# A change to a kernel

A Trainium2 kernel in raw Bass. Each change is traced through the code before it is run; then its result is given, and at the end why.

## The inputs

The reference program's inputs, by name, type and shape:

~~~text
x: float32 [4, 256, 256]
ctx_512: float32 [4, 256, 64]
L0_attn_q_kernel: float32 [256, 2048]
L0_attn_k_kernel: float32 [256, 512]
L0_attn_v_kernel: float32 [256, 512]
L0_attn_out_kernel: float32 [2048, 256]
L0_xattn_W_k: float32 [64, 64]
L0_xattn_b_k: float32 [64]
L0_xattn_ln_gamma: float32 [256]
L0_xattn_ln_beta: float32 [256]
L0_ffn_gate_w: float32 [256, 64]
L0_ffn_bias: float32 [64]
L0_ffn_w_gate: float32 [64, 256, 96]
L0_ffn_w_up: float32 [64, 256, 96]
L0_ffn_w_down: float32 [64, 96, 256]
L0_ffn_ws_gate: float32 [256, 96]
L0_ffn_ws_up: float32 [256, 96]
L0_ffn_ws_down: float32 [96, 256]
L1_attn_Wq: float32 [256, 1536]
L1_attn_Wk: float32 [256, 1536]
L1_attn_Wv: float32 [256, 384]
L1_attn_Wb: float32 [256, 12]
L1_attn_Wa: float32 [256, 12]
L1_attn_Wg: float32 [256, 384]
L1_attn_Wo: float32 [384, 256]
L1_attn_conv_wq: float32 [1536, 4]
L1_attn_conv_wk: float32 [1536, 4]
L1_attn_conv_wv: float32 [384, 4]
L1_attn_A_log: float32 [12]
L1_attn_dt_bias: float32 [12]
L1_attn_norm_w: float32 [32]
L1_xattn_Wq: float32 [2048, 256]
L1_xattn_w_kc_q: float32 [16, 128, 192]
L1_xattn_w_kc_kv: float32 [16, 128, 64]
L1_xattn_W_qr: float32 [16, 192, 64]
L1_xattn_W_kr: float32 [16, 64, 64]
L1_xattn_Wo: float32 [256, 2048]
L1_ffn_sim_matrix: float32 [256, 16]
L1_ffn_gates: float32 [16]
L1_ffn_q_proj: float32 [16, 256, 128]
L1_ffn_k_proj: float32 [16, 256, 128]
L1_ffn_v_proj: float32 [16, 256, 128]
L1_ffn_o_proj: float32 [16, 128, 256]
~~~

## The kernel

This version passes the check below. Parts that the changes do not touch are left out, as marked.

~~~python
from contextlib import ExitStack
import numpy as np
import concourse.bass as bass
from concourse import mybir
F32 = mybir.dt.float32
I32 = mybir.dt.int32
U32 = mybir.dt.uint32
ALU = mybir.AluOpType
ACT = mybir.ActivationFunctionType
AX = mybir.AxisListType.X
ds = bass.ds
P = 128
BATCH, SEQ, DIM, CTX = 4, 256, 256, 64
TOKENS = BATCH * SEQ
TILES = TOKENS // P
KC = DIM // P
LN_EPS = 1e-5
A_HEADS, A_KV, A_HD, A_WINDOW, A_CAP = 16, 4, 128, 128, 50.0
A_G = A_HEADS // A_KV
M_E, M_K, M_F, M_GROUPS, M_KG, M_SCALE = 64, 6, 96, 8, 4, 2.5
M_CAP = 2 * (2 * 128 * M_K // M_E)
D_H, D_K, D_V, D_CONV = 12, 128, 32, 4
X_H, X_K, X_CQ, X_R = 16, 128, 192, 64
X_HALF = X_CQ // 2
F_E, F_H = 16, 128
def constants():
    f = np.float32
# ... lines 28 to 46 stand in the diff
    def pair_table(dim):
        iv = (f(1.0) / np.power(f(10000.0), (np.arange(0, dim, 2, dtype=f) / f(dim)))).astype(f)
        a = (np.arange(SEQ, dtype=f)[:, None] * iv[None, :]).astype(f)
        return np.repeat(a, 2, axis=1).T
    big = pair_table(X_CQ)
    low, high = np.r_[0:X_HALF, 0:32], np.r_[X_HALF:X_CQ, X_HALF:P]
    parts["x_cos0"], parts["x_sin0"] = np.cos(big[low]), -np.sin(big[low])
    parts["x_cos1"], parts["x_sin1"] = np.cos(big[high]), np.sin(big[high])
    parts["x_cos2"] = np.cos(big[np.r_[32:X_HALF, P:X_CQ]])
    parts["x_sin2"] = np.concatenate([np.sin(big[P:X_CQ]), -np.sin(big[32:X_HALF])], 0)
    small = pair_table(CTX)
    parts["k_cos"] = np.concatenate([np.cos(small)] * 2, 0)
    swapped = np.concatenate([np.sin(small[CTX // 2:]), -np.sin(small[:CTX // 2])], 0)
    parts["k_sin"] = np.concatenate([swapped] * 2, 0)
    parts["f_mask"] = np.where(np.arange(SEQ)[None, :] - P <= row, 0.0, -1e30)
    at, off = {}, 0
    for k, v in parts.items():
        at[k] = (off, v.shape[1])
        off += v.shape[1]
    return np.concatenate([np.asarray(v, f) for v in parts.values()], 1), at
class Env:
    def __init__(self, nc, ctx, at):
        self.nc, self.at = nc, at
        self.x = ctx.enter_context(nc.sbuf_tensor("x", [P, TILES, DIM], F32))
        self.xT = ctx.enter_context(nc.sbuf_tensor("xT", [P, KC, TOKENS], F32))
        self.const = ctx.enter_context(nc.sbuf_tensor("const", [P, sum(n for _, n in at.values())], F32))
    def c(self, name):
        off, n = self.at[name]
        return self.const[:, off:off + n]
CREDIT = 8
def done(i, per, n):
    return i * per + (CREDIT + n)
def credit(engine, *steps):
    for s in steps:
        engine.sem_inc(s, CREDIT)
def tools(nc, ctx, tag):
    own = []
    def clear():
        nc.clear_and_free_semaphores(own)
        nc.all_engine_barrier()
    ctx.callback(clear)
    def sb(name, shape, dt=F32):
        return ctx.enter_context(nc.sbuf_tensor(f"{tag}_{name}", shape, dt))
    def ps(name, shape, dt=F32):
        return ctx.enter_context(nc.psum_tensor(f"{tag}_{name}", shape, dt))
    def sem(name):
# ... lines 93 to 185 stand in the diff
                        pe.matmul(lg[:, u % 2, 0:SEQ], qkT[:, 0, o:o + P], qkT[:, 1 + i, o:o + SEQ], start=True, stop=True)
                        pe.matmul(lg[:, u % 2, SEQ:SEQ + P], qkT[:, 0, o + P:o + SEQ], qkT[:, 1 + i, o + P:o + SEQ], start=True, stop=True).then_inc(logits_done, 1)
                    def weighted(u):
                        b, i = divmod(u, A_G)
                        pe.wait_ge(mask_done, done(g, UN, u + 1))
                        pe.wait_ge(normed, done(g, UN, u - 1))
                        if u == 0:
                            pe.wait_ge(v_copied, done(g, 2, 2))
                        pe.matmul(pv[:, u % 2, 0:A_HD + 1], masked[:, u % 3, 0:P], v[:, 2 * b, :], start=True, stop=True)
                        pe.matmul(pv[:, u % 2, SEQ:SEQ + A_HD + 1], masked[:, u % 3, P:SEQ], v[:, 2 * b, :], start=True, stop=False)
                        pe.matmul(pv[:, u % 2, SEQ:SEQ + A_HD + 1], masked[:, u % 3, SEQ:SEQ + P], v[:, 2 * b + 1, :], start=False, stop=True).then_inc(weighted_done, 1)
                    def turn(j):
# ... lines 198 to 233 stand in the diff
                        dve.tensor_copy(v[:, 4 * h:4 * h + 4, 0:A_HD], pj[:, h, :].rearrange("p (j n) -> p j n", n=P)).then_inc(v_copied, 1)
                    for u in range(UN):
                        tiles = pv[:, u % 2, :].rearrange("p (n c) -> p n c", n=2)
# ... lines 237 to 255 stand in the diff
                        pool.wait_ge(weighted_done, done(g, UN, u - 2))
# ... lines 257 to 263 stand in the diff
                    act.wait_ge(capped_done, done(g, UN, u + 1))
                    act.wait_ge(mask_done, done(g, UN, u - 1))
# ... lines 266 to 280 stand in the diff
    with ExitStack() as ctx:
        sb, ps, sem = tools(nc, ctx, "xc")
        ctx_sb, w_sb, b_sb = sb("ctx", [CTX, TOKENS]), sb("w", [CTX, CTX]), sb("b", [CTX, 1])
        g_sb, be_sb = sb("g", [P, DIM]), sb("be", [P, DIM])
        kvT, kv, oT = sb("kvT", [CTX, TOKENS]), sb("kv", [P, TILES, CTX]), sb("oT", [CTX, TOKENS])
        half = sb("half", [P, TILES])
        stats, mv, var, rstd = ([sb(f"{n}{j}", shape) for j in range(3)] for n, shape in
                                (("stats", [P, TILES, 6]), ("mv", [P, TILES, 2]), ("var", [P, TILES]), ("rstd", [P, TILES])))
        shift = sb("shift", [P, TILES])
        n1, n2, n3, e = sb("n1", [P, RING, DIM]), sb("n2", [P, RING, DIM]), sb("n3", [P, RING, DIM]), sb("e", [P, RING, DIM])
        mx, total, rec = sb("mx", [P, TILES]), sb("total", [P, TILES]), sb("rec", [P, TILES])
        kp, kt, tp = ps("kp", [P, 2, 512]), ps("kt", [P, 2, 512]), ps("tp", [P, 4, 512])
# ... lines 293 to 296 left out
        tile_ready, turned, o_done, o_copied, sim_done, shift_done = (
            sem(n) for n in ("tile_ready", "turned", "o_done", "o_copied", "sim_done", "shift_done"))
        copied = [sem("copied0"), sem("copied1")]
        centered, scaled, shifted, max_done, exp_done, rec_done, added = (
            sem(n) for n in ("centered", "scaled", "shifted", "max_done", "exp_done", "rec_done", "added"))
        tile2_ready, turned2, copied2 = sem("tile2_ready"), sem("turned2"), sem("copied2")
        sim = lambda t: tp[:, t // 2, DIM * (t % 2):DIM * (t % 2) + DIM]
        with nc.Block() as block:
            @block.sync
            def _(sp):
                sp.dma_start(ctx_sb[:], ctxT).then_inc(kv_loaded, 16)
                sp.dma_start(w_sb[:], wkT).then_inc(kv_loaded, 16)
                sp.dma_start(b_sb[:], bk.rearrange("(d o) -> d o", o=1)).then_inc(kv_loaded, 16)
                sp.dma_start(g_sb[:], gamma.rearrange("(o d) -> o d", o=1).to_broadcast([P, DIM])).then_inc(affine_loaded, 16)
                sp.dma_start(be_sb[:], beta.rearrange("(o d) -> o d", o=1).to_broadcast([P, DIM])).then_inc(affine_loaded, 16)
                ew.prefetch(sp)
            @block.tensor
            def _(pe):
# ... lines 315 to 318 left out
                for t in range(TILES):
                    mm = pe.transpose(kt[:, 0, CTX * t:CTX * t + CTX], kvT[:, P * t:P * t + P], env.c("ident")[0:CTX, 0:CTX])
                mm.then_inc(kv_turned, 1)
                def turn(ready, bank, done_sem, th, kc):
                    for j in range(4):
                        t = 4 * th + j
                        pe.wait_ge(ready, t + 1)
                        mm = pe.transpose(bank[:, P * j:P * j + P], env.x[:, t, P * kc:P * kc + P], env.c("ident"))
                    mm.then_inc(done_sem, 1)
                def attend(c):
                    pe.wait_ge(copied[c], 2)
                    for b in range(2 * c, 2 * c + 2):
                        for k in range(KC):
                            mm = pe.matmul(kp[0:CTX, c, SEQ * (b % 2):SEQ * (b % 2) + SEQ], kv[:, 2 * b + k, :], env.xT[:, k, SEQ * b:SEQ * b + SEQ], start=(k == 0), stop=(k == KC - 1))
                    mm.then_inc(o_done, 1)
                def similar(c):
                    pe.wait_ge(o_copied, c + 1)
                    pe.wait_ge(copied[0], 2)
                    pe.wait_ge(copied[1], 2)
# ... lines 338 to 342 left out
                for th in range(2):
                    for kc in range(KC):
# ... lines 345 to 354 left out
            def _(act):
                act.wait_ge(kv_loaded, 48)
                for c in range(2):
                    act.wait_ge(kv_done, c + 1)
                    act.activation(kvT[:, 512 * c:512 * c + 512], kp[0:CTX, c, :], ACT.Identity, bias=b_sb[:, 0:1]).then_inc(biased, 1)
                act.wait_ge(kv_turned, 1)
                act.copy(kv[:], kt[:, 0, :].rearrange("p (t d) -> p t d", d=CTX)).then_inc(kv_copied, 1)
                for th in range(2):
                    act.wait_ge(turned, 2 * th + 2)
                    act.copy(env.xT[:, 1, 512 * th:512 * th + 512], tp[:, 2 * th + 1, :]).then_inc(copied[th], 1)
                def center(t):
                    act.wait_ge(shift_done, t // H + 1)
                    if t >= RING:
                        act.wait_ge(scaled, t - RING + 1)
                    act.activation(n1[:, t % RING, :], sim(t), ACT.Identity, bias=shift[:, t:t + 1], scale=rstd[1][:, t:t + 1]).then_inc(centered, 1)
                def power(t):
                    act.wait_ge(max_done, t + 1)
                    if t >= RING:
                        act.wait_ge(added, t - RING + 1)
                    act.activation(e[:, t % RING, :], n3[:, t % RING, :], ACT.Exp, bias=mx[:, t:t + 1], accum_out=total[:, t:t + 1]).then_inc(exp_done, 1)
                for i in range(TILES + 3):
                    if i < TILES:
                        center(i)
                    if i >= 3:
                        power(i - 3)
                act.wait_ge(o_done, 2)
                for th in range(2):
                    act.wait_ge(turned2, 2 * th + 2)
                    act.copy(env.xT[:, 1, 512 * th:512 * th + 512], (kp, kt)[th][:, 1, :]).then_inc(copied2, 1)
                view = ew.x_rows.rearrange("(t p) c -> p t c", p=P)
                for n in range(2):
                    act.wait_ge(tile2_ready, H * n + H)
                    act.dma_start(view[:, H * n:H * n + H, :], env.x[:, H * n:H * n + H, :]).then_inc(ew.kept, 16)
            @block.vector
            def _(dve):
# ... lines 390 to 407 left out
                for th in range(2):
                    dve.wait_ge(turned, 2 * th + 1)
                    dve.tensor_copy(env.xT[:, 0, 512 * th:512 * th + 512], tp[:, 2 * th, :]).then_inc(copied[th], 1)
# ... lines 411 to 424 left out
                def finish(t):
                    dve.wait_ge(exp_done, t + 1)
                    dve.reciprocal(rec[:, t:t + 1], total[:, t:t + 1]).then_inc(rec_done, 1)
                    dve.wait_ge(rec_done, t + 1)
                    dve.scalar_tensor_tensor(env.x[:, t, :], e[:, t % RING, :], rec[:, t:t + 1], env.x[:, t, :], ALU.mult, ALU.add).then_inc(added, 1)
                for i in range(TILES + 3):
# ... lines 431 to 434 left out
                    if i >= 3:
                        dve.wait_ge(added, i - 2)
# ... lines 437 to 444 left out
                dve.tensor_copy(env.xT[:, 0, 0:512], kp[:, 0, :]).then_inc(copied2, 1)
# ... lines 446 to 448 left out
                dve.tensor_copy(env.xT[:, 0, 512:1024], kt[:, 0, :]).then_inc(copied2, 1)
            @block.gpsimd
            def _(pool):
                def root(j, c):
                    pool.wait_ge(var_done[j], c + 1)
                    pool.tensor_tensor(rstd[j][:, H * c:H * c + H], var[j][:, H * c:H * c + H], half[:, H * c:H * c + H], ALU.pow).then_inc(rstd_done[j], 1)
                pool.memset(half[:], -0.5).then_inc(half_done, 1)
                ew.clear_source(pool)
                pool.wait_ge(half_done, 1)
                root(0, 0)
                root(0, 1)
                pool.wait_ge(affine_loaded, 32)
                root(1, 0)
                root(1, 1)
                for t in range(TILES):
                    pool.wait_ge(centered, t + 1)
                    pool.tensor_tensor(n2[:, t % RING, :], n1[:, t % RING, :], g_sb[:], ALU.mult).then_inc(scaled, 1)
                    pool.wait_ge(scaled, t + 1)
                    if t >= RING:
                        pool.wait_ge(exp_done, t - RING + 1)
                    pool.tensor_tensor(n3[:, t % RING, :], n2[:, t % RING, :], be_sb[:], ALU.add).then_inc(shifted, 1)
                    if t == TILES - 2:
                        root(2, 0)
                root(2, 1)
# ... lines 473 to 481 left out
class Experts:
    def __init__(self, nc, ctx, a, x_rows, placed):
        sb, _, sem = tools(nc, ctx, "mw")
# ... lines 485 to 487 left out
        self.rows = sb("rows", [P, M_TILES, DIM])
# ... lines 489 to 502 left out
    def clear_source(self, pool):
        pool.memset(self.rows[:, 0:M_K, :], 0.0).then_inc(self.cleared, 1)
    def prefetch(self, sp):
# ... lines 506 to 512 left out
        for t in range(TILES):
            sp.dma_start(self.placed[P * t:P * t + P, 0:M_K * DIM], self.rows[:, 0:M_K, :].rearrange("p k c -> p (k c)")).then_inc(self.filled, 16)
# ... lines 515 to 517 left out
def routed_experts(nc, env, ew, first):
    G, GE, NG = M_GROUPS, M_E // M_GROUPS, M_GROUPS4
    A, B = slice(0, M_CAP), slice(M_PAD, M_PAIR)
    with ExitStack() as ctx:
        sb, ps, sem = tools(nc, ctx, "me")
# ... lines 523 to 536 left out
        picked, wk = sb("picked", [P, M_K, TILES, M_E]), sb("wk", [P, M_K, TILES])
# ... lines 538 to 541 left out
        op, hp, tp, ht = ps("op", [P, 2, 512]), ps("hp", [P, 2, 512]), ps("tp", [P, 2, 512]), ps("ht", [P, 2, 512])
# ... lines 543 to 547 left out
        x_turned, xs_copied, hidden, silu_done, prod_done, prod_turned, prod_copied, heads_done, tails_done, heads_kept, tails_kept = (
            sem(n) for n in ("x_turned", "xs_copied", "hidden", "silu_done", "prod_done", "prod_turned", "prod_copied", "heads_done", "tails_done", "heads_kept", "tails_kept"))
        scattered, got_loaded, summed, s_down, s_added = sem("scattered"), [sem(f"got_loaded{r}") for r in range(M_GOT)], sem("summed"), sem("s_down"), sem("s_added")
        spent = xsT[:].rearrange("p n k e s -> p (n k e s)")
        weighted = spent[:, 0:4 * DIM].rearrange("p (n k c) -> p n k c", k=2, c=DIM)
        first_two = spent[:, 4 * DIM:6 * DIM].rearrange("p (n c) -> p n c", c=DIM)
        stats, mv, var, rstd, half = sb("stats", [P, TILES, 6]), sb("mv", [P, TILES, 2]), sb("var", [P, TILES]), sb("rstd", [P, TILES]), sb("half", [P, TILES])
        w_ready, w_scaled, two_added, complete, stats_done, aggr_done, var_done, half_done, rstd_done, tile_ready, turned, copied = (
            sem(n) for n in ("w_ready", "w_scaled", "two_added", "complete", "stats_done", "aggr_done", "var_done", "half_done", "rstd_done", "tile_ready", "turned", "copied"))
        got = ew.rows[:].rearrange("p n c -> p (n c)")
        keysT = hp[0:M_E, :, :].rearrange("p a b -> p (a b)")
        with nc.Block() as block:
            @block.sync
            def _(sp):
                for g in range(M_RING, NG):
                    sp.wait_ge(hidden, g - M_RING + 1)
                    ew.load_gate_up(sp, g)
                    sp.wait_ge(tails_done, (g - M_RING) // 2 + 1)
                    ew.load_down(sp, g)
                sp.wait_ge(scattered, 16 * M_TILES)
                for t in range(TILES):
                    r = t % M_GOT
                    if t >= M_GOT:
                        sp.wait_ge(summed, 4 * (t - M_GOT + 1))
                        sp.wait_ge(w_scaled, 2 * (t - M_GOT + 1))
                    sp.dma_start(got[:, M_K * DIM * r:M_K * DIM * (r + 1)], ew.placed[P * t:P * t + P, 0:M_K * DIM]).then_inc(got_loaded[r], 16)
                first.prefetch(sp)
            @block.tensor
            def _(pe):
# ... lines 577 to 594 left out
                def turn(b):
                    pe.wait_ge(gathered[b], 48)
                    if b == 0:
                        pe.wait_ge(s_silu, 2)
                    else:
                        pe.wait_ge(xs_copied, 2 * b)
                    for k in range(KC):
                        for u in range(2):
                            mm = pe.transpose(tp[:, 0, 2 * P * k + P * u:2 * P * k + P * u + P], ew.rows[:, 3 * b + u, k:DIM:KC], env.c("ident"))
                    mm.then_inc(x_turned, 1)
                    for k in range(KC):
                        mm = pe.transpose(tp[:, 1, P * k:P * k + P], ew.rows[:, 3 * b + 2, k:DIM:KC], env.c("ident"))
                    mm.then_inc(x_turned, 1)
# ... lines 608 to 664 left out
                for n in range(4):
                    bank = (tp, ht)[n // 2]
# ... lines 667 to 679 left out
            def _(act):
# ... lines 681 to 717 left out
            def _(dve):
# ... lines 719 to 832 left out
                H = TILES // 2
# ... lines 834 to 869 left out
            def _(pool):
# ... lines 871 to 898 left out
                def root(c):
                    pool.wait_ge(var_done, c + 1)
                    at = slice(TILES // 2 * c, TILES // 2 * c + TILES // 2)
# ... lines 902 to 910 left out
D_N = D_H * D_V
G_, B_, GAM_, END_ = range(4)
class DeltaFirst:
    def __init__(self, nc, ctx, a):
        sb, _, sem = tools(nc, ctx, "df")
# ... lines 916 to 918 left out
        self.w_loaded, self.ab_loaded, self.log_loaded, self.conv_loaded = (sem(n) for n in ("w_loaded", "ab_loaded", "log_loaded", "conv_loaded"))
# ... lines 920 to 929 left out
def delta_attention(nc, env, first, a, blk_a, blk_t, blk_tt):
    wq, wk = a["L1_attn_Wq"], a["L1_attn_Wk"]
# ... lines 932 to 936 left out
    with ExitStack() as ctx:
        sb, ps, sem = tools(nc, ctx, "dh")
# ... lines 939 to 955 left out
        U = [sb(f"U{q}", [P, N8, 64]) for q in range(2)]
# ... lines 957 to 960 left out
        wv, cw = sb("wv", [P, KC, D_N]), sb("cw", [P, 3, D_CONV])
# ... lines 962 to 965 left out
        wo_s, wg_s, nw = sb("wo", [P, 3, DIM]), sb("wg", [P, KC, D_N]), sb("nw", [P, 1])
# ... lines 967 to 969 left out
        pj, tp, lv, bd = ps("pj", [P, 2, 512]), ps("tp", [P, 2, 512]), ps("lv", [P, 2, 512]), ps("bd", [P, 2, 512])
        conv_loaded, zeroed, z_filled = first.conv_loaded, sem("zeroed"), sem("z_filled")
        w_loaded = [first.w_loaded, sem("w_loaded1")]
        at_out, blk_in, t_out, tb_out = sem("at_out"), sem("blk_in"), sem("t_out"), sem("tb_out")
        u_in, tt_in = [sem(f"u_in{q}") for q in range(2)], [sem(f"tt_in{q}") for q in range(2)]
        projected, tap0_done, tapped, silu_done = (sem(n) for n in ("projected", "tap0_done", "tapped", "silu_done"))
        turned, k0_copied, squared, summed, smalls, pow_done, gq_done = (
            sem(n) for n in ("turned", "k0_copied", "squared", "summed", "smalls", "pow_done", "gq_done"))
        gm_done, seg_done, exp_done, em_done, eb_done = (sem(n) for n in ("gm_done", "seg_done", "exp_done", "em_done", "eb_done"))
# ... lines 979 to 991 left out
        v_projected, v_tapped, v_conv, v_silu, v_turned, v_copied = (
            sem(n) for n in ("v_projected", "v_tapped", "v_conv", "v_silu", "v_turned", "v_copied"))
        o_squared, o_summed, o_small, o_rstd, o_normed = (sem(n) for n in ("o_squared", "o_summed", "o_small", "o_rstd", "o_normed"))
        gated, gate_silu, weighted, og_done, og_turned, og_copied, out_done, added = (
            sem(n) for n in ("gated", "gate_silu", "weighted", "og_done", "og_turned", "og_copied", "out_done", "added"))
        stats_done, aggr_done, var_done, half_done, rstd_done, tile_ready, x_turned, x_copied = (
# ... lines 998 to 1011 left out
        DE, S, R, QS, OR = ((lambda h, lo=lo: cut(h, lo, 128, "p (b d) -> p b d", b=BATCH)) for lo in range(1152, 1792, 128))
# ... lines 1013 to 1016 left out
        bank = lambda h: lv if h == LAST else bd
# ... lines 1018 to 1029 left out
        with nc.Block() as block:
            @block.sync
            def _(sp):
# ... lines 1033 to 1036 left out
                def blocks_out(i):
                    row = 64 * (i // 2 % 2) + 32 * (i % 2)
# ... lines 1039 to 1043 left out
                def solve_io(g):
                    rows = slice(64 * (g % 2), 64 * (g % 2) + 64)
# ... lines 1046 to 1066 left out
                def blocks_in(l):
                    row = 64 * (l // 2 % 2) + 32 * (l % 2)
# ... lines 1069 to 1098 left out
            def _(pe):
# ... lines 1100 to 1197 left out
                def turn(i, n):
                    m, c = divmod(n, 2)
                    pe.wait_ge(silu_done, 8 * i + 4 * m + 4)
                    if n < 2:
                        pe.wait_ge(exp_done, 2 * i + n + 1)
                    else:
                        pe.wait_ge(squared, 4 * i + n - 1)
                    if n == 2:
                        pe.wait_ge(k0_copied, i + 1)
                    for b in range(BATCH):
                        mm = pe.transpose(tp[:, n % 2, P * b:P * b + P], chunk(i, c)[:, m, b, :], env.c("ident"))
                    mm.then_inc(turned, 1)
# ... lines 1210 to 1879 left out
                    pool.tensor_tensor(E[a % 2][c][:], all4("upto"), spread(by_cb(a, G_)[:, c, :], P), ALU.mult).then_inc(gm_done, 1)
# ... lines 1881 to 1887 left out
                    pool.tensor_tensor(E[a % 2][c][:], E[a % 2][c][:], all4("upto"), ALU.mult).then_inc(em_done, 1)
# ... lines 1889 to 1955 left out
def latent_and_mixture(nc, env, a, w_table, out):
    ctxT, wq, wkcq, wqrP, wkrT, wkv, woT = (a[k] for k in ("ctxT", "L1_xattn_Wq", "L1_xattn_w_kc_q", "L1_xattn_W_qrP", "L1_xattn_W_krT", "L1_xattn_w_kc_kv", "L1_xattn_WoT"))
# ... lines 1958 to 1964 left out
    H, HALF, U, SLOTS, RING = TILES // 2, TOKENS // 2, 3, 6, 3
    F_SCALE, MIN = float(F_H) ** -0.5, 2
    GROUPS = [((3, 2), (5, 3), (8, 4), (12, 4), (0, 3)), ((0, 4), (4, 4), (8, 4), (12, 4))]
    use = lambda c, x: F_E * c + x
    scaled_at = lambda c, x: use(c, x) - U + 1
    group_of = lambda c, x: [g for g, (lo, count) in enumerate(GROUPS[c]) if lo <= x < lo + count][0]
    with ExitStack() as ctx:
        sb, ps, sem = tools(nc, ctx, "la")
# ... lines 1973 to 2012 left out
        tr, cxp, po = [banks[:, 5, :], banks[:, 2, :]], banks[:, 6, :], banks[:, 7, :]
        logits = banks[:, 2, :]
        x_tp = [[banks[:, 0, :], banks[:, 1, :]], [banks[:, 6, :], banks[:, 7, :]]]
# ... lines 2016 to 2019 left out
        loaded, k_done, k_rot, kt_done, kt_copied, padded = (sem(n) for n in ("loaded", "k_done", "k_rot", "kt_done", "kt_copied", "padded"))
        w_loaded, absorbed, mo_done, qb_done, qc_done, sc_done, tr_done, cx_done, po_done = (
            sem(n) for n in ("w_loaded", "absorbed", "mo_done", "qb_done", "qc_done", "sc_done", "tr_done", "cx_done", "po_done"))
        absorbed_copied, qc_copied, exp_done, eT_copied = (sem(n) for n in ("absorbed_copied", "qc_copied", "exp_done", "eT_copied"))
        mo_copied, rope_done, max_done, rec_done, normed, cx_copied, added, rotated = (
# ... lines 2025 to 2027 left out
        stats_done, aggr_done, var_ready, sq_ready, rstd_ready, inv_ready, tile_ready, x_turned, x_copied = (
# ... lines 2029 to 2033 left out
        used, y_done, y_copied, y_step, scaled, acc_done, kept, k_kept, wo_loaded = (
            sem(n) for n in ("used", "y_done", "y_copied", "y_step", "scaled", "acc_done", "kept", "k_kept", "wo_loaded"))
        v_turned, v_copied, s_done, masked, s_max, s_nmax, s_exp, s_rec, s_normed, p_turned, p_copied, a_done, a_copied = (
# ... lines 2037 to 2039 left out
        bank = lambda j, b: b % 2 if j == LAST else 0
        turn_bank = lambda j, a: a if j == LAST else 0
        with nc.Block() as block:
            @block.sync
            def _(sp):
# ... lines 2045 to 2078 left out
                rows = out.rearrange("b (u p) c -> p (b u) c", p=P)
# ... lines 2080 to 2084 left out
            def _(pe):
                def absorb(i):
# ... lines 2087 to 2089 left out
                    for k in range(KC):
                        bank = qb[:, k, 0:384].rearrange("p (n c) -> p n c", n=3)
# ... lines 2092 to 2147 left out
                def turn(j, b, a):
                    u = BATCH * j + b
                    pe.wait_ge(normed, u + 1)
                    if j == LAST and a == 1 and b == 0:
                        pe.wait_ge(rope_done, 6 * PAIRS)
                    elif j == LAST and b:
                        pe.wait_ge(eT_copied, 2 * u + a - 1)
                    elif 2 * u + a:
                        pe.wait_ge(eT_copied, 2 * u + a)
                    for l in range(2):
                        for n in range(2):
                            mm = pe.transpose(tr[turn_bank(j, a)][:, P * (2 * l + n):P * (2 * l + n) + P], en[:, u % 2, a, n, P * l:P * l + P], env.c("ident"))
                    mm.then_inc(tr_done, 1)
# ... lines 2161 to 2264 left out
                def turn_x(c):
                    if c == 0:
                        pe.wait_ge(exp_done, BATCH * PAIRS)
                    else:
                        pe.wait_ge(w_copied, 1)
                        pe.wait_ge(added, BATCH * PAIRS)
                    for t in range(H * c, H * c + H):
                        pe.wait_ge(tile_ready, t + 1)
                        for k in range(KC):
                            mm = pe.transpose(x_tp[c][k][:, P * (t % H):P * (t % H) + P], env.x[:, t, P * k:P * k + P], env.c("ident"))
                    mm.then_inc(x_turned, 1)
# ... lines 2276 to 2301 left out
                def scaled_expert(c, x):
                    n, first, last = use(c, x), x == (U if c == 0 else 0), x == F_E - 1
# ... lines 2304 to 2408 left out
            def _(act):
# ... lines 2410 to 2520 left out
            def _(dve):
# ... lines 2522 to 2574 left out
                def add(j, b):
                    dve.wait_ge(po_done, BATCH * j + b + 1)
                    dve.tensor_tensor(env.x[:, 2 * b:2 * b + 2, :], env.x[:, 2 * b:2 * b + 2, :], po.rearrange("p (n c) -> p n c", n=2), ALU.add).then_inc(added, 1)
# ... lines 2578 to 2583 left out
                dve.tensor_scalar(sim_inv[:, 0, :], po[:, 0:F_E], 1e-24, None, ALU.max).then_inc(sim_ready, 1)
# ... lines 2585 to 2621 left out
                def x_stats(t):
                    dve.wait_ge(added, BATCH * LAST + t // 2 + 1)
# ... lines 2624 to 2635 left out
                def normalise(t):
                    dve.wait_ge(rstd_ready, t // H + 1)
                    dve.tensor_scalar(env.x[:, t, :], env.x[:, t, :], mv[:, t, 0:1], rstd[:, t:t + 1], ALU.subtract, ALU.mult).then_inc(tile_ready, 1)
                experts = lambda z: z.rearrange("p (t o) -> p t o", o=1).to_broadcast([P, H, F_E])
                rows = lambda z: z.rearrange("p (o e) -> p o e", o=1).to_broadcast([P, H, F_E])
# ... lines 2641 to 2669 left out
                def scale(c, x):
# ... lines 2671 to 2678 left out
                    dve.tensor_tensor(xe[(n - U) % RING][:], env.xT[:, :, HALF * c:HALF * c + HALF], wb[c][:, x:x + 1, :].to_broadcast([P, KC, HALF]), ALU.mult).then_inc(scaled, 1)
                def keep_first_half():
                    dve.wait_ge(y_step, 5)
                    for m in range(3):
# ... lines 2683 to 2686 left out
                        dve.tensor_tensor(qkv[:, m, 0:HALF], acc[0][m], y[0][:, m, :], ALU.add).then_inc(kept, 1)
                def keep_second_half():
                    dve.wait_ge(acc_done, 3)
                    dve.tensor_copy(qkv[:, 0, HALF:TOKENS], acc[1][0]).then_inc(kept, 1)
                    dve.wait_ge(used, 2 * F_E)
                    dve.tensor_copy(qkv[:, 2, HALF:TOKENS], acc[1][2]).then_inc(kept, 1)
                def copy_values(c):
                    dve.wait_ge(v_turned, c + 1)
                    dve.tensor_copy(vt[:, H * c:H * c + H, :], v_tp.rearrange("p (t h) -> p t h", t=H)).then_inc(v_copied, 1)
# ... lines 2696 to 2760 left out
                dve.wait_ge(x_turned, 1)
                dve.tensor_copy(env.xT[:, 0, 0:HALF], x_tp[0][0]).then_inc(x_copied, 1)
# ... lines 2763 to 2819 left out
            @block.gpsimd
            def _(pool):
# ... lines 2822 to 2838 left out
                for c in range(2):
                    pool.wait_ge(stored, 16 * c + 16)
                    for g, (lo, n) in enumerate(GROUPS[c]):
                        pool.dma_start(wb[c][:, lo:lo + n, :], w_table[lo:lo + n, HALF * c:HALF * c + HALF].rearrange("(o e) t -> o e t", o=1).to_broadcast([P, n, HALF])).then_inc(wb_loaded[c][g], 16)
                pool.wait_ge(wb_loaded[0][4], 16)
                for n in range(U):
                    pool.wait_ge(y_copied, 3 * n + 3)
                    pool.tensor_tensor(y[n], y[n], wb[0][:, n:n + 1, :].to_broadcast([P, 3, HALF]), ALU.mult).then_inc(y_step, 1)
                for n in range(1, U):
                    pool.wait_ge(y_step, U + n - 1)
                    pool.tensor_tensor(y[0], y[0], y[n], ALU.add).then_inc(y_step, 1)
                for t in range(TILES):
                    pool.wait_ge(o_var_ready, t + 1)
                    pool.tensor_tensor(o_rstd[:, t:t + 1], o_var[:, t:t + 1], minus_half[:, 0:1], ALU.pow).then_inc(o_rstd_ready, 1)
def build(nc, a, const_at, out):
    x_rows = nc.dram_tensor("x_rows", [TOKENS, DIM], F32).ap()
    placed = nc.dram_tensor("placed", [TOKENS, M_RANKS * DIM], F32).ap()
    w_table = nc.dram_tensor("w_table", [F_E, TOKENS], F32).ap()
# ... lines 2857 to 2864 stand in the diff
                ew = Experts(nc, held, a, x_rows, placed)
                cross_with_norms(nc, env, ew, a["ctxT"], a["L0_xattn_W_kT"], a["L0_xattn_b_k"], a["L0_xattn_ln_gamma"], a["L0_xattn_ln_beta"])
                routed_experts(nc, env, ew, first)
            delta_attention(nc, env, first, a, *delta_blocks)
        latent_and_mixture(nc, env, a, w_table, out)
def pair_columns(w):
    first, second = w[0::2], w[1::2]
    return np.concatenate([first[:, :, :X_HALF], second[:, :, :32], first[:, :, X_HALF:], second[:, :, X_HALF:P],
                           second[:, :, 32:X_HALF], second[:, :, P:]], 2)
def kernel(**inputs):
    import concourse.bacc as bacc
    from concourse.bass_utils import run_bass_kernel_spmd
    given = {k: np.asarray(v) for k, v in inputs.items()}
    turned = {
# ... lines 2879 to 2884 left out
    const, const_at = constants()
    arrays = {k: np.ascontiguousarray(v) for k, v in {**given, **turned, "const": const}.items()}
# ... lines 2887 to 2892 left out
~~~

## The check

Each version is built for the chip and then run in the instruction-level simulator with its race detector on. The run must end, and the outputs must be finite and agree with the reference within bounds. A version can fail by a data race, a semaphore race, a deadlock, NaN or inf, wrong values, a read of memory that it has not written, or a refusal by the build. The simulator fills memory that was never written with NaN and refuses most reads of bytes that still belong to an earlier tile.

## Change 1, to the kernel above

~~~diff
--- before.py
+++ after.py
@@ -28,19 +28,19 @@
     col, row = np.arange(P)[None, :], np.arange(P)[:, None]
     parts = {}
     parts["ident"] = (row == col)
-    parts["ones"] = np.ones((P, P))
-    parts["upto"] = (row <= col)
-    parts["after"] = (row > col)
-    parts["before"] = (row < col)
     frac = (np.arange(0, A_HD, 2, dtype=f) / f(A_HD)).astype(f)
     inv = (f(1.0) / np.power(f(10000.0), frac)).astype(f)
     ang = (np.arange(SEQ, dtype=f)[None, :] * np.concatenate([inv, inv])[:, None]).astype(f)
-    sign = np.where(row < P // 2, 1.0, -1.0)
+    sign = np.where(row < P // 2, -1.0, 1.0)
     parts["a_cos"] = np.tile(np.cos(ang), (1, 2))
     parts["a_sin"] = np.tile(np.sin(ang), (1, 2)) * sign
     q = np.arange(SEQ)[None, :]
     m0 = (q >= row) & (q <= row + A_WINDOW)
     parts["a_mask"] = np.concatenate([m0, (row <= col)], 1)
+    parts["ones"] = np.ones((P, P))
+    parts["upto"] = (row <= col)
+    parts["after"] = (row > col)
+    parts["before"] = (row < col)
     parts["m_head"] = (row // 32 == np.arange(4)[None, :])
     parts["m_tail"] = (row // 16 == np.arange(8)[None, :])
     parts["lower16"] = np.repeat(row % 32 >= 16, 1, 1)
@@ -93,93 +93,75 @@
         own.append(nc.alloc_semaphore(f"{tag}_{name}"))
         return own[-1]
     return sb, ps, sem
-def load_inputs(nc, env, x_in, const_in):
-    with ExitStack() as ctx:
-        sb, ps, sem = tools(nc, ctx, "load")
-        loaded, turned, copied = sem("loaded"), sem("turned"), sem("copied")
-        tp = ps("tp", [P, 4, 512])
-        with nc.Block() as block:
-            @block.sync
-            def _(sp):
-                sp.dma_start(env.x[:], x_in.rearrange("b (u p) c -> p (b u) c", p=P)).then_inc(loaded, 16)
-                sp.dma_start(env.const[:], const_in).then_inc(loaded, 16)
-                sp.wait_ge(loaded, 32)
-            @block.tensor
-            def _(pe):
-                pe.wait_ge(loaded, 32)
-                turn_x(pe, env, tp, turned, None)
-            @block.vector
-            def _(dve):
-                for n in range(4):
-                    dve.wait_ge(turned, n + 1)
-                    dve.tensor_copy(env.xT[:, n // 2, 512 * (n % 2):512 * (n % 2) + 512], tp[:, n, :]).then_inc(copied, 1)
-def turn_x(pe, env, tp, turned, tile_ready):
-    for kc in range(KC):
-        for th in range(2):
-            for j in range(4):
-                t = 4 * th + j
-                if tile_ready is not None and kc == 0:
-                    pe.wait_ge(tile_ready, t + 1)
-                mm = pe.transpose(tp[:, 2 * kc + th, P * j:P * j + P], env.x[:, t, P * kc:P * kc + P], env.c("ident"))
-            mm.then_inc(turned, 1)
-def window_attention(nc, env, wq, wk, wv, wo):
+def window_attention(nc, env, x_in, const_in, wq, wk, wv, wo):
     SCALE = float(A_HD) ** -0.5
     HALF = A_HD // 2
     CH = TOKENS // 512
     QCH = CH * (A_G + 1)
     PJ = QCH + 2
     UN = BATCH * A_G
+    TURNS = UN // 2
+    START = sum(env.at[n][1] for n in ("ident", "a_cos", "a_sin", "a_mask"))
     with ExitStack() as ctx:
         sb, ps, sem = tools(nc, ctx, "wa")
         wqs, wks, wvs = sb("wq", [P, KC, A_G * A_HD]), sb("wk", [P, KC, A_HD]), sb("wv", [P, KC, A_HD])
         wos = sb("wo", [P, A_G, DIM])
         qkT = sb("qkT", [P, A_G + 1, TOKENS])
         v = sb("v", [P, TILES, A_HD + 1])
-        t_cos, t_sin = sb("t_cos", [P, 2, 512]), sb("t_sin", [P, 2, 512])
+        swap, t_cos, t_sin = sb("swap", [P, 2, 512]), sb("t_cos", [P, 2, 512]), sb("t_sin", [P, 2, 512])
         capped, probs, masked = sb("capped", [P, 2, 384]), sb("probs", [P, 2, 384]), sb("masked", [P, 3, 384])
         rec, enc, encT = sb("rec", [P, 2, 2]), sb("enc", [P, 4, 2, A_HD]), sb("encT", [P, A_G, TOKENS])
         pj, lg, pv, po = ps("pj", [P, 2, 512]), ps("lg", [P, 2, 512]), ps("pv", [P, 2, 512]), ps("po", [P, 2, 512])
+        x_loaded = [sem(f"x_loaded{th}") for th in range(2)]
+        ident_loaded, tables_loaded, rest_loaded, x_turned, x_low, x_high = (
+            sem(n) for n in ("ident_loaded", "tables_loaded", "rest_loaded", "x_turned", "x_low", "x_high"))
         w_loaded, wo_loaded = sem("w_loaded"), sem("wo_loaded")
         projected, logits_done, weighted_done, out_done = sem("projected"), sem("logits_done"), sem("weighted_done"), sem("out_done")
-        cos_done, sin_done, v_copied, rec_done, normed, added = sem("cos_done"), sem("sin_done"), sem("v_copied"), sem("rec_done"), sem("normed"), sem("added")
+        cos_done, swapped, sin_done, v_copied, rec_done, normed, added = (sem(n) for n in ("cos_done", "swapped", "sin_done", "v_copied", "rec_done", "normed", "added"))
         turned, enc_copied = sem("turned"), sem("enc_copied")
         rotated, mask_done, capped_done, exp_done = sem("rotated"), sem("mask_done"), sem("capped_done"), sem("exp_done")
+        q_bank = [pj[:, 0, :], pj[:, 1, :], pv[:, 0, :], pv[:, 1, :]]
+        x_tp = [(pv[:, 0, :], pv[:, 1, :]), (po[:, 0, :], po[:, 1, :])]
         with nc.Block() as block:
             @block.sync
             def _(sp):
+                rows = x_in.rearrange("b (u p) c -> p (b u) c", p=P)
+                for th in range(2):
+                    sp.dma_start(env.x[:, 4 * th:4 * th + 4, :], rows[:, 4 * th:4 * th + 4, :]).then_inc(x_loaded[th], 16)
                 with sp.Fori(0, A_KV) as g:
                     sp.wait_ge(projected, done(g, PJ, 0))
+                    sp.dma_start(wks[:], wk.rearrange("(k p) n -> p k n", p=P)[:, :, ds(g * A_HD, A_HD)]).then_inc(w_loaded, 16)
                     sp.dma_start(wqs[:], wq.rearrange("(k p) n -> p k n", p=P)[:, :, ds(g * (A_G * A_HD), A_G * A_HD)]).then_inc(w_loaded, 16)
-                    sp.dma_start(wks[:], wk.rearrange("(k p) n -> p k n", p=P)[:, :, ds(g * A_HD, A_HD)]).then_inc(w_loaded, 16)
                     sp.dma_start(wvs[:], wv.rearrange("(k p) n -> p k n", p=P)[:, :, ds(g * A_HD, A_HD)]).then_inc(w_loaded, 16)
                     sp.wait_ge(out_done, done(g, TILES, 0))
                     sp.dma_start(wos[:], wo.rearrange("(g i p) n -> p g i n", p=P, i=A_G)[:, ds(g, 1), :, :].rearrange("p g i n -> p (g i) n")).then_inc(wo_loaded, 16)
             @block.tensor
             def _(pe):
                 credit(pe, projected, logits_done, weighted_done, out_done, turned)
+                pe.wait_ge(ident_loaded, 16)
+                for th in range(2):
+                    pe.wait_ge(x_loaded[th], 16)
+                    for k in range(KC):
+                        for j in range(4):
+                            mm = pe.transpose(x_tp[th][k][:, P * j:P * j + P], env.x[:, 4 * th + j, P * k:P * k + P], env.c("ident"))
+                        mm.then_inc(x_turned, 1)
                 with pe.Fori(0, A_KV) as g:
                     pe.wait_ge(w_loaded, g * 48 + 48)
                     def bank_free(n):
                         if n < 2:
                             pe.wait_ge(v_copied, done(g, 2, n - 1))
+                            pe.wait_ge(x_low, n + 1)
+                            pe.wait_ge(x_high, n + 1)
+                        elif n < 4:
+                            pe.wait_ge(normed, done(g, UN, 0))
                         else:
-                            pe.wait_ge(sin_done, done(g, 2 * QCH, 2 * (n - 1)))
-                    for n in range(QCH):
-                        m, c = divmod(n, CH)
-                        bank_free(n)
-                        for k in range(KC):
-                            w = wks[:, k, :] if m == 0 else wqs[:, k, A_HD * (m - 1):A_HD * m]
-                            mm = pe.matmul(pj[:, n % 2, :], w, env.xT[:, k, 512 * c:512 * c + 512], start=(k == 0), stop=(k == KC - 1))
-                        mm.then_inc(projected, 1)
-                    for h in range(2):
-                        bank_free(QCH + h)
-                        for j in range(4):
-                            t = 4 * h + j
-                            for k in range(KC):
-                                mm = pe.matmul(pj[:, h, P * j:P * j + P], env.xT[:, k, P * t:P * t + P], wvs[:, k, :], start=(k == 0), stop=(k == KC - 1))
-                        mm.then_inc(projected, 1)
+                            last = n - 3 if n < QCH else n - 1
+                            pe.wait_ge(cos_done, done(g, QCH, last))
+                            pe.wait_ge(swapped, done(g, 2 * QCH, 2 * last))
                     def logits(u):
                         b, i = divmod(u, A_G)
+                        if u == 0:
+                            pe.wait_ge(enc_copied, done(g, TURNS, 0))
                         pe.wait_ge(capped_done, done(g, UN, u - 1))
                         pe.wait_ge(rotated, done(g, QCH, CH * (i + 1) + b // 2 + 1))
                         o = SEQ * b
@@ -198,36 +180,69 @@
                         pe.wait_ge(normed, done(g, UN, 2 * j + 2))
                         if j == 0:
                             pe.wait_ge(added, done(g, TILES, 0))
+                        elif j == TURNS - 1:
+                            pe.wait_ge(capped_done, done(g, UN, UN))
                         else:
-                            pe.wait_ge(enc_copied, done(g, UN // 2, j - 1))
+                            pe.wait_ge(enc_copied, done(g, TURNS, j - 1))
+                        bank = lg[:, 0, :] if j == TURNS - 1 else po[:, j % 2, :]
                         for n in range(4):
-                            mm = pe.transpose(po[:, j % 2, P * n:P * n + P], enc[:, (2 * j + n // 2) % 4, n % 2, :], env.c("ident"))
+                            mm = pe.transpose(bank[:, P * n:P * n + P], enc[:, (2 * j + n // 2) % 4, n % 2, :], env.c("ident"))
                         mm.then_inc(turned, 1)
-                    for u in range(UN + 3):
+                    def output(t):
+                        if t == 0:
+                            pe.wait_ge(wo_loaded, g * 16 + 16)
+                            pe.wait_ge(enc_copied, done(g, TURNS, TURNS - 2))
+                        elif t == 1:
+                            pe.wait_ge(enc_copied, done(g, TURNS, TURNS - 1))
+                        elif t == 6:
+                            pe.wait_ge(enc_copied, done(g, TURNS, TURNS))
+                        pe.wait_ge(added, done(g, TILES, t - 1))
+                        for i in range(A_G):
+                            mm = pe.matmul(po[:, (t + 1) % 2, 0:DIM], encT[:, i, P * t:P * t + P], wos[:, i, :], start=(i == 0), stop=(i == A_G - 1))
+                        mm.then_inc(out_done, 1)
+                    for n in range(QCH):
+                        m, c = divmod(n, CH)
+                        bank_free(n)
+                        for k in range(KC):
+                            w = wks[:, k, :] if m == 0 else wqs[:, k, A_HD * (m - 1):A_HD * m]
+                            mm = pe.matmul(q_bank[n % 4], w, env.xT[:, k, 512 * c:512 * c + 512], start=(k == 0), stop=(k == KC - 1))
+                        mm.then_inc(projected, 1)
+                    logits(0)
+                    logits(1)
+                    for h in range(2):
+                        bank_free(QCH + h)
+                        for j in range(4):
+                            t = 4 * h + j
+                            for k in range(KC):
+                                mm = pe.matmul(pj[:, h, P * j:P * j + P], env.xT[:, k, P * t:P * t + P], wvs[:, k, :], start=(k == 0), stop=(k == KC - 1))
+                        mm.then_inc(projected, 1)
+                    for u in range(2, UN + 2):
                         if u < UN:
                             logits(u)
-                        if 2 <= u < UN + 2:
-                            weighted(u - 2)
+                        weighted(u - 2)
                         if u >= 4 and u % 2 == 0:
                             turn((u - 4) // 2)
-                    pe.wait_ge(wo_loaded, g * 16 + 16)
-                    pe.wait_ge(enc_copied, done(g, UN // 2, UN // 2))
-                    for t in range(TILES):
-                        pe.wait_ge(added, done(g, TILES, t - 1))
-                        for i in range(A_G):
-                            mm = pe.matmul(po[:, t % 2, 0:DIM], encT[:, i, P * t:P * t + P], wos[:, i, :], start=(i == 0), stop=(i == A_G - 1))
-                        mm.then_inc(out_done, 1)
+                    turn(TURNS - 2)
+                    output(0)
+                    output(1)
+                    turn(TURNS - 1)
+                    for t in range(2, TILES):
+                        output(t)
             @block.vector
             def _(dve):
                 credit(dve, cos_done, sin_done, v_copied, rec_done, normed, added)
                 dve.memset(v[:, :, A_HD:A_HD + 1], 1.0)
+                for th in range(2):
+                    dve.wait_ge(x_turned, 2 * th + 1)
+                    dve.tensor_copy(env.xT[:, 0, 512 * th:512 * th + 512], x_tp[th][0]).then_inc(x_low, 1)
+                dve.wait_ge(tables_loaded, 16)
                 with dve.Fori(0, A_KV) as g:
                     for n in range(QCH):
                         dve.wait_ge(projected, done(g, PJ, n + 1))
+                        dve.wait_ge(swapped, done(g, 2 * QCH, 2 * n + 2))
                         dve.wait_ge(rotated, done(g, QCH, n - 1))
-                        dve.tensor_tensor(t_cos[:, n % 2, :], pj[:, n % 2, :], env.c("a_cos"), ALU.mult).then_inc(cos_done, 1)
-                        dve.tensor_tensor(t_sin[0:HALF, n % 2, :], pj[HALF:P, n % 2, :], env.c("a_sin")[HALF:P, :], ALU.mult).then_inc(sin_done, 1)
-                        dve.tensor_tensor(t_sin[HALF:P, n % 2, :], pj[0:HALF, n % 2, :], env.c("a_sin")[0:HALF, :], ALU.mult).then_inc(sin_done, 1)
+                        dve.tensor_tensor(t_cos[:, n % 2, :], q_bank[n % 4], env.c("a_cos"), ALU.mult).then_inc(cos_done, 1)
+                        dve.tensor_tensor(t_sin[:, n % 2, :], swap[:, n % 2, :], env.c("a_sin"), ALU.mult).then_inc(sin_done, 1)
                     dve.wait_ge(weighted_done, done(g, UN, 0))
                     for h in range(2):
                         dve.wait_ge(projected, done(g, PJ, QCH + h + 1))
@@ -237,19 +252,20 @@
                         dve.wait_ge(weighted_done, done(g, UN, u + 1))
                         dve.reciprocal(rec[:, u % 2, :].rearrange("p (n o) -> p n o", o=1), tiles[:, :, A_HD:A_HD + 1]).then_inc(rec_done, 1)
                         dve.wait_ge(rec_done, done(g, UN, u + 1))
-                        dve.wait_ge(turned, done(g, UN // 2, u // 2 - 1))
+                        dve.wait_ge(turned, done(g, TURNS, u // 2 - 1))
                         dve.tensor_tensor(enc[:, u % 4, :, :], tiles[:, :, 0:A_HD], rec[:, u % 2, :].rearrange("p (n o) -> p n o", o=1).to_broadcast([P, 2, A_HD]), ALU.mult).then_inc(normed, 1)
                     for t in range(TILES):
                         dve.wait_ge(out_done, done(g, TILES, t + 1))
-                        dve.tensor_tensor(env.x[:, t, :], env.x[:, t, :], po[:, t % 2, 0:DIM], ALU.add).then_inc(added, 1)
+                        dve.tensor_tensor(env.x[:, t, :], env.x[:, t, :], po[:, (t + 1) % 2, 0:DIM], ALU.add).then_inc(added, 1)
             @block.gpsimd
             def _(pool):
                 credit(pool, rotated, mask_done)
+                pool.wait_ge(tables_loaded, 16)
                 with pool.Fori(0, A_KV) as g:
                     pool.wait_ge(logits_done, done(g, UN, 0))
                     for n in range(QCH):
                         m, c = divmod(n, CH)
-                        pool.wait_ge(sin_done, done(g, 2 * QCH, 2 * n + 2))
+                        pool.wait_ge(sin_done, done(g, QCH, n + 1))
                         pool.tensor_tensor(qkT[:, m, 512 * c:512 * c + 512], t_cos[:, n % 2, :], t_sin[:, n % 2, :], ALU.add).then_inc(rotated, 1)
                     for u in range(UN):
                         pool.wait_ge(exp_done, done(g, UN, u + 1))
@@ -257,7 +273,12 @@
                         pool.tensor_tensor(masked[:, u % 3, :], probs[:, u % 2, :], env.c("a_mask"), ALU.mult).then_inc(mask_done, 1)
             @block.scalar
             def _(act):
-                credit(act, capped_done, exp_done, enc_copied)
+                credit(act, swapped, capped_done, exp_done, enc_copied)
+                def swap_halves(g, n):
+                    act.wait_ge(projected, done(g, PJ, n + 1))
+                    act.wait_ge(sin_done, done(g, QCH, n - 1))
+                    act.copy(swap[0:HALF, n % 2, :], q_bank[n % 4][HALF:P, :]).then_inc(swapped, 1)
+                    act.copy(swap[HALF:P, n % 2, :], q_bank[n % 4][0:HALF, :]).then_inc(swapped, 1)
                 def cap_and_exp(g, u):
                     act.wait_ge(logits_done, done(g, UN, u + 1))
                     act.activation(capped[:, u % 2, :], lg[:, u % 2, 0:384], ACT.Tanh, scale=SCALE / A_CAP).then_inc(capped_done, 1)
@@ -266,15 +287,25 @@
                     act.activation(probs[:, u % 2, :], capped[:, u % 2, :], ACT.Exp, scale=A_CAP).then_inc(exp_done, 1)
                 def copy_turned(g, j):
                     b, i = divmod(2 * j, A_G)
-                    act.wait_ge(turned, done(g, UN // 2, j + 1))
+                    act.wait_ge(turned, done(g, TURNS, j + 1))
                     act.wait_ge(out_done, done(g, TILES, 0))
-                    act.copy(encT[:, i:i + 2, SEQ * b:SEQ * b + SEQ], po[:, j % 2, :].rearrange("p (i t) -> p i t", i=2)).then_inc(enc_copied, 1)
+                    bank = lg[:, 0, :] if j == TURNS - 1 else po[:, j % 2, :]
+                    act.copy(encT[:, i:i + 2, SEQ * b:SEQ * b + SEQ], bank.rearrange("p (i t) -> p i t", i=2)).then_inc(enc_copied, 1)
+                act.dma_start(env.const[:, 0:P], const_in[:, 0:P]).then_inc(ident_loaded, 16)
+                act.dma_start(env.const[:, P:START], const_in[:, P:START]).then_inc(tables_loaded, 16)
+                for th in range(2):
+                    act.wait_ge(x_turned, 2 * th + 2)
+                    act.copy(env.xT[:, 1, 512 * th:512 * th + 512], x_tp[th][1]).then_inc(x_high, 1)
+                act.dma_start(env.const[:, START:], const_in[:, START:]).then_inc(rest_loaded, 16)
                 with act.Fori(0, A_KV) as g:
+                    for n in range(QCH):
+                        swap_halves(g, n)
                     for u in range(UN + 3):
                         if u < UN:
                             cap_and_exp(g, u)
                         if u >= 4 and u % 2 == 0:
                             copy_turned(g, (u - 4) // 2)
+                act.wait_ge(rest_loaded, 16)
 def cross_with_norms(nc, env, ew, ctxT, wkT, bk, gamma, beta):
     SCALE, EPS, H = float(DIM) ** -0.5, 1e-6, TILES // 2
     RING = 4
@@ -2857,8 +2888,7 @@
     delta_blocks = [nc.dram_tensor(f"delta_{n}", [P, 32 * 32], F32).ap() for n in ("a", "t", "tt")]
     with ExitStack() as ctx:
         env = Env(nc, ctx, const_at)
-        load_inputs(nc, env, a["x"], a["const"])
-        window_attention(nc, env, a["L0_attn_q_kernel"], a["L0_attn_k_kernel"], a["L0_attn_v_kernel"], a["L0_attn_out_kernel"])
+        window_attention(nc, env, a["x"], a["const"], a["L0_attn_q_kernel"], a["L0_attn_k_kernel"], a["L0_attn_v_kernel"], a["L0_attn_out_kernel"])
         with ExitStack() as delta:
             first = DeltaFirst(nc, delta, a)
             with ExitStack() as held:
~~~

### Trace

1. Inventory.
- constants(): the "ones/upto/after/before" parts move behind a_mask, and the sign of a_sin flips.
- load_inputs and turn_x go. Their loads and transposes move into window_attention, with x_loaded[2], ident_loaded, tables_loaded, rest_loaded, x_turned, x_low and x_high. x_tp lies over pv and po.
- New buffer swap (4 KiB per partition), new semaphore swapped; q_bank rotates over pj0, pj1, pv0, pv1.
- sp: x loads added, wk before wq.
- PE: x transposes, new bank_free, logits(0) and logits(1) ahead of the v projections, last turn into lg bank 0, output(t) into po[(t+1)%2], new tail.
- DVE: x_low copies, one sin product from swap. Pool: sin_done counted once per chunk. ACT: swap_halves, x_high copies, const DMAs, copy_turned bank choice.
- build(): the call changes.

2. Numbers: CH=2, QCH=10, PJ=12, UN=4*4=16, TURNS=8, TILES=8. done(g,per,n)=g*per+8+n.

3. Constants. START = 128+512+512+384 = 1536, and the parts now open with ident, a_cos, a_sin, a_mask, so the three DMA slices tile the table. PE waits for ident_loaded 16, DVE and pool for tables_loaded 16, and ACT ends on rest_loaded 16. Each semaphore has one DMA, so 16 means all landed.

4. Sign. Before, t_sin rows 0:64 took pj[64:128] times a_sin rows 64:128, signed -1. Now swap[0:HALF] holds those values and a_sin rows 0:64 are signed -1. The angles repeat between the halves, so the products agree; the other half likewise gives +1.

5. x transposes. th=0 goes to pv0 and pv1, th=1 to po0 and po1; x_turned becomes 1,2,3,4. DVE waits for 1 and 3, ACT for 2 and 4, each for its own bank. bank_free(0) waits x_low 1 and x_high 1, and bank_free(1) waits 2 and 2, so xT is complete for c=0 and c=1, and pv and po are drained before chunk 2 writes pv0. Each projection reads only a finished half.

6. Projection banks. Chunk n overwrites chunk n-4, so n-3 consumers must be done: n=4 waits cos_done 1 and swapped 2; n=9 waits 6 and 12. For v, n=10 waits 9 and 18 (pj0 last held chunk 8), and n=11 waits 10 and 20 (pj1 held 9). n=2 and 3 wait normed done(g,16,0), which covers pv of the previous group. weighted(0) writes pv0 after bank_free(10), so chunk 6 has been read. Could ACT and DVE read one q bank together? `dve.wait_ge(swapped, done(g, 2 * QCH, 2 * n + 2))` puts DVE behind both ACT copies.

7. swap and t_sin slots. swap_halves(n) waits sin_done n-1, hence chunk n-2 is consumed. DVE waits rotated n-1 before reusing slot n%2. Pool waits sin_done n+1, matching the single increment. ACT copies from PSUM partition 64 to SBUF partition 0 in fp32; ScalarE may read PSUM and write SBUF, and both starts are quadrant boundaries.

8. logits(0) waits rotated 3 (chunks 0 and 2) and enc_copied done(g,8,0), which releases lg0 from the previous group's last turn. logits(1) waits 5. All q projections precede these in PE order, so no cycle appears.

9. Turns on PE. Which j does the loop issue? `for u in range(2, UN + 2)` gives u=2..17, and the unchanged guard `if u >= 4 and u % 2 == 0: turn((u - 4) // 2)` fires at 4,6,...,14,16: j=0,1,...,5,6. The old range(UN+3) reached 18 and so j=7. After the new loop stand turn(TURNS - 2) = turn(6), then output(0), output(1), turn(7). So turn(6) is issued twice, and turned rises by 9 per group instead of 8.

10. First consequence, g=0. The first turn(6), at u=16, writes po[:, 0, :] and raises turned to 8+7=15. ACT's copy_turned(6) waits done(0,8,7)=15 and reads po0. PE then runs weighted(15) and the second turn(6). Its waits are normed done(0,16,14)=22 and, as j is neither 0 nor 7, enc_copied done(0,8,5)=13. The first turn(6) already met both. enc_copied 15 would be needed to say copy_turned(6) has read po0; 13 covers only j=0..4.

11. Does anything else order them? Between the two turns, weighted(15) waits mask_done done(0,16,16) and normed 15. mask_done 16 needs exp 15, which ACT issues at u=15, before copy_turned(6) at u=16 of its loop. That shows nothing about the copy. DVE's normed chain does not wait on enc_copied either. So PE's second write of po0 and ACT's read of po0 are unordered, on the same bank and partitions. The bytes would be equal, yet the accesses conflict, and the Trainium skill's PSUM page says a TensorE write and a ScalarE access of one bank and quadrant raise a collision.

12. Second consequence. The duplicate raises turned to 16. copy_turned(7) waits done(0,8,8)=16 and reads lg[:, 0, :], while the real turn(7) comes after output(0) and output(1) and lifts turned to 17. ACT can read lg0 before or during the write, so encT for batch 3, heads 2 and 3, can take old logits. PE's turn(7) waits capped 16 and normed 16, nothing after the copy. That is a second race, with wrong values likely. From g=1 the surplus grows, and copies release still earlier.

13. Remaining places. output(0) writes po1, waiting enc_copied 6 (turn 5 drained); output(1) writes po0 with 7; outputs 6 and 7 need j=6 and 7 and wait 8. DVE reads the same (t+1)%2 bank. These are consistent. Extra increments only loosen waits, so no hang follows. turned is incremented by PE alone, in order, so its surplus is not itself an ambiguous pair of incrementers. clear() still follows the block.

14. Weighing. The rope rewrite, loads and bank rotation close. The doubled turn(6) leaves PE's write of po0 unordered with ACT's copy in the first group, on every schedule; the lg0 race follows shortly, and wrong values are only its later effect. The forecast is a data race reported by the detector on po bank 0 (or lg bank 0).

Verdict before the run: it fails with a data race (chance of passing: 3 in 100).

### Result

The version failed with a data race.

~~~text
PsumBankConflict: PSUM bank conflict (core 0): PE WRITE(wa_po) and the earlier Activation READ(wa_po) both use PSUM bank 6, partitions 0-31, and nothing orders them: the earlier instruction is Activation instruction #64 and engine PE is only synchronized with Activation instructions through #63.
Prior Instruction I-1238 : ACT TensorCopy wait:S[wa_out_done]>=R[Activation_tmp_1128] out=[dt.float32@wa_encT_set+768:[[4096, 128], [1024, 2], [1, 256]]] in=[dt.float32@wa_po_set:[[1024, 128], [1, 512]]]  update:S[wa_enc_copied]++1
Current Instruction I-473 :  PE Matmult wait:S[wa_enc_copied]>=R[PE_tmp_457] out=[dt.float32@wa_po_set:[[1024, 128], [1, 128]]] in=[dt.float32@const_set:[[4365, 128], [1, 128]], dt.float32@wa_enc_set:[[1024, 128], [1, 128]]] start_tensor_calc=True stop_tensor_calc=True is_transpose=True tile_size=(128, 128) tile_position=(0, 0) 
~~~

## Trying a fix

Steps 9 to 11 found it: the message's PE write of `wa_po` is the repeated `turn(6)`, and ACT #64, writing `wa_encT` at +768 (batch 3, head 0), is `copy_turned(6)`. The loop already issues `turn(6)`, so dropping `turn(TURNS - 2)` restores eight turns and their counts.

~~~diff
--- before.py
+++ after.py
@@ -223,5 +223,4 @@
                         if u >= 4 and u % 2 == 0:
                             turn((u - 4) // 2)
-                    turn(TURNS - 2)
                     output(0)
                     output(1)
~~~

Each group then raises `turned` by exactly 8, so `copy_turned(7)` waits for the real write of `lg[:, 0, :]`. `output(0)` takes po1 after copy 5, `output(1)` takes po0 after copy 6, and outputs 6 and 7 wait for copy 7. No wait asks for the removed increment, so no deadlock is expected. The remaining risk is a second fault that the early stop hid in the projections or in later blocks. Chance of passing: 90 in 100.

The patched version passed the check.

The pass confirms the patched version in the simulator, though it was not run on a chip. The patch cures the fault: the second write of po bank 0 is gone and `turned` rises by eight per group. It adds no wait and keeps the change's overlap. The other place to mend was the guard: stopping it before u=16 and keeping the tail call would put turn 6 after `weighted(15)`. That variant was not run.

## Why change 1 failed

The deciding rule is in the message and on the Trainium skill's PSUM page: accesses by two engines to one PSUM bank and quadrant need an ordering. Before the change, `range(UN + 3)` issued each turn once, with no call after the loop. Turn j then waited for copy j-2, the last reader of its po bank. A chip would be exposed too: the page says overlap there raises a collision and can corrupt the read. Whether the two overlap in time on a chip was not run.

The trace in hindsight. The forecast of the trace was right, by the right cause. Steps 9 to 11 decided it: the doubled `turn(6)` and the wait of 13.

Step 11 is off in one detail: "weighted(15) waits mask_done done(0,16,16) and normed 15". The wait is `done(g, UN, u - 1)`, so the count is 14, value 22. The conclusion stands.

The second fault of step 12, `copy_turned(7)` released at 16 before the real `turn(7)`, is not shown by the failing run, which stopped at the first. The patched version lacks it, since there 16 is reached by `turn(7)` in the first group. Its pass is in line with the steps that closed the rope, load and bank changes.

To carry over. When the last trips of a software-pipelined loop are unrolled after it, list the indices that the loop's guard still issues and compare them with the tail. A repeated producer can also release consumers early, because its count runs ahead.
